# A change to a kernel

A Trainium2 kernel in Tile. Each change is traced through the code before it is run; then its result is given, and at the end why.

## The kernel

This version passes the check below. Parts that the changes do not touch are left out, as marked.

~~~python
from contextlib import ExitStack
import concourse.bass as bass
import concourse.tile as tile
from concourse import mybir
from concourse.masks import make_identity, make_upper_triangular
from concourse._compat import with_exitstack
F32 = mybir.dt.float32
F16 = mybir.dt.float16
I32 = mybir.dt.int32
U32 = mybir.dt.uint32
AF = mybir.ActivationFunctionType
ALU = mybir.AluOpType
AX = mybir.AxisListType
LN_EPS = 1e-5
TOPK = 4
# ... lines 16 to 18 left out
def kernel_body(
# ... lines 20 to 22 left out
    WsT: bass.AP,
    bs: bass.AP,
    WiT: bass.AP,
# ... lines 26 to 28 left out
    WgT: bass.AP,
# ... lines 30 to 38 left out
    w2sT: bass.AP,
    out: bass.AP,
):
    nc = tc.nc
    B, S, D = x.shape
    N = AT.shape[0]
    E = gwT.shape[1]
    I = w2T.shape[1]
    P = 128
    NC = D // P
    NG = 4
    J = B * S // (NG * P)
    L = 32
    CH = P * J // L
    T = 2 * P
    PARTS = ((0,), (1, 2), (3,))
    PART = {g: p for p, gs in enumerate(PARTS) for g in gs}
    JT = [len(gs) * J for gs in PARTS]
    RP = [len(gs) * J * P for gs in PARTS]
# ... lines 58 to 64 stand in the diff
    keep = ctx.enter_context(tc.tile_pool(name="keep", bufs=4))
    work = ctx.enter_context(tc.tile_pool(name="work", bufs=2))
    small = ctx.enter_context(tc.tile_pool(name="small", bufs=1))
    ps_gu = ctx.enter_context(tc.tile_pool(name="ps_gu", bufs=2, space=bass.MemoryType.PSUM))
    ps_y = ctx.enter_context(tc.tile_pool(name="ps_y", bufs=2, space=bass.MemoryType.PSUM))
    ps_t = ctx.enter_context(tc.tile_pool(name="ps_t", bufs=2, space=bass.MemoryType.PSUM))
    ps_r = ctx.enter_context(tc.tile_pool(name="ps_r", bufs=1, space=bass.MemoryType.PSUM))
    ps_b = ctx.enter_context(tc.tile_pool(name="ps_b", bufs=1, space=bass.MemoryType.PSUM))
    dram = ctx.enter_context(tc.tile_pool(name="dram", bufs=1, space=bass.MemoryType.DRAM))
    ctx.enter_context(tc.manual_schedule())
    def quarter(t, g):
        half = S // 2
        return t[g // 2, (g % 2) * half : (g % 2 + 1) * half, :].rearrange("(p j) d -> p j d", j=J)
    def rows_of(g):
        return xs[PART[g]].rearrange("(g p j) d -> p g j d", p=P, j=J)[:, PARTS[PART[g]].index(g)]
    xs, ys, scattered = {}, {}, {}
    for h in range(len(PARTS)):
        xs[h] = dram.tile([RP[h], D], F32, tag=f"xs{h}", name=f"xs_{h}")
        ys[h] = dram.tile([TOPK * RP[h] + NT[h] * P, D], F32, tag=f"ys{h}", name=f"ys_{h}")
        scattered[h] = []
    xn = {}
    def load_x(g):
        xn[g] = keep.tile([P, J, D], F32, tag="xn", name=f"xn_{g}", bufs=2)
        for j in range(0, J, 2):
            nc.sync.dma_start(out=xn[g][:, j : j + 2, :], in_=quarter(x, g)[:, j : j + 2, :])
    warm = const.tile([P, 1], F32, name="warm")
# ... lines 91 to 114 stand in the diff
    nc.gpsimd.memset(ones, 1.0)
    iota_i = const.tile([P, E], I32, name="iota_i")
    nc.gpsimd.iota(iota_i, pattern=[[1, E]], base=0, channel_multiplier=0)
    iota_s = const.tile([P, P], F16, name="iota_s")
    nc.gpsimd.iota(iota_s, pattern=[[1, P]], base=0, channel_multiplier=0,
                   allow_small_or_imprecise_dtypes=True)
    val = const.tile([P, JM, TOPK], F32, name="val")
    nc.gpsimd.iota(val, pattern=[[P * J, JM // J], [1, J], [0, TOPK]], base=1,
                   channel_multiplier=J, allow_small_or_imprecise_dtypes=True)
    spare = const.tile([P, NM], F32, name="spare")
    nc.gpsimd.iota(spare, pattern=[[P, NM]], base=0, channel_multiplier=1,
                   allow_small_or_imprecise_dtypes=True)
    kth = const.tile([P, TOPK], F32, name="kth")
    nc.gpsimd.iota(kth, pattern=[[1, TOPK]], base=0, channel_multiplier=0,
                   allow_small_or_imprecise_dtypes=True)
    iota_p = const.tile([P, 1], F32, name="iota_p")
    nc.gpsimd.iota(iota_p, pattern=[[1, 1]], base=0, channel_multiplier=1,
                   allow_small_or_imprecise_dtypes=True)
    before = const.tile([P, P], F32, name="before")
    make_upper_triangular(nc, before, diag=False)
    going = {}
    for n in sorted(set(JT)):
        going[n] = const.tile([P, E, n], F32, name=f"going_{n}")
        nc.gpsimd.memset(going[n], 1.0)
        nc.gpsimd.memset(going[n][:, :, 0:1], 0.0)
    u_tok = const.tile([P, J, NG, 32], F32, name="u_tok")
    nc.gpsimd.memset(u_tok, 0.0)
    nc.gpsimd.memset(u_tok[:, :, :, ONE : ONE + 1], 40.0)
    a_bd = const.tile([P, P], F32, name="a_bd")
    nc.gpsimd.memset(a_bd, 0.0)
    h_in = const.tile([P, CH], F32, name="h_in")
# ... lines 146 to 152 stand in the diff
    w13 = const.tile([P, E, NC, 2 * I], F32, name="w13")
    w2 = const.tile([P, E, D], F32, name="w2")
    wob = const.tile([P, D], F32, name="wob")
    def load_experts():
        for e in range(0, E, 4):
            for c in range(NC):
                nc.sync.dma_start(
                    out=w13[:, e : e + 4, c, :],
                    in_=w13T[e : e + 4, c * P : (c + 1) * P, :].rearrange("e p f -> p e f"),
                )
            nc.sync.dma_start(
                out=w2[:, e : e + 4, :], in_=w2T[e : e + 4].rearrange("e p f -> p e f")
            )
    def load_others():
        nc.sync.dma_start(out=w13s, in_=w13sT.rearrange("(c p) f -> p c f", p=P))
        nc.sync.dma_start(out=w2s, in_=w2sT)
        for g in range(NG):
# ... lines 170 to 195 stand in the diff
                pb[:, at : at + w], lhsT=ones[0:1, :], rhs=brow[:, at : at + w],
# ... lines 197 to 203 stand in the diff
        mv = small.tile([P, J, 2], F32, tag="mv", name=f"mv_{g}")
        for j in range(J):
# ... lines 206 to 212 stand in the diff
        rs2[g] = rs[:, 1, :]
        nc.vector.tensor_scalar_add(v[:, 0, :], mv[:, :, 1], LN_EPS)
        nc.vector.reciprocal(t[:, 0, :], v[:, 0, :])
        nc.vector.tensor_mul(v[:, 1, :], t[:, 0, :], mv[:, :, 1])
        nc.vector.tensor_scalar_add(v[:, 1, :], v[:, 1, :], LN_EPS)
        bits = small.tile([P, 2, J], I32, tag="bits", name=f"bits_{g}")
# ... lines 219 to 236 stand in the diff
        for c in range(NC):
            for b in range(2):
# ... lines 239 to 320 stand in the diff
            for jj in range(j, j + 4):
# ... lines 322 to 328 stand in the diff
        for k in range(TOPK):
            nc.vector.tensor_tensor(
# ... lines 331 to 340 stand in the diff
        nc.tensor.matmul(pr[:, 0:E], lhsT=before, rhs=rows, start=True, stop=True)
        nc.tensor.matmul(pr[:, E : 2 * E], lhsT=ones, rhs=rows, start=True, stop=True)
        pos = small.tile([P, E, jt], F32, tag="pos", name=f"pos_{h}")
        nc.vector.tensor_tensor_scan(
# ... lines 345 to 351 stand in the diff
        nt = small.tile([P, E], F32, tag="nt", name=f"nt_{h}")
        nc.vector.tensor_copy(nt, ci)
        end = small.tile([P, 1, E], F32, tag="end", name=f"end_{h}")
        nc.vector.tensor_tensor_scan(end[:, 0, :], ones[:, 0:E], nt, 0.0, ALU.mult, ALU.add)
        off = small.tile([P, E, 1], F32, tag="off", name=f"off_{h}")
        nc.vector.tensor_sub(off[:, :, 0], end[:, 0, :], nt)
        nc.vector.scalar_tensor_tensor(
            off[:, :, 0], off[:, :, 0], float(P), pr[:, 0:E], ALU.mult, ALU.add
        )
# ... lines 361 to 372 stand in the diff
        nc.vector.tensor_copy(slot, sf)
        sa = small.tile([P, jt * TOPK], I32, tag="sa", name=f"sa_{h}")
        nc.vector.tensor_single_scalar(sa, slot, P.bit_length() - 1, op=ALU.logical_shift_right)
        fa = small.tile([P, jt * TOPK], F32, tag="fa", name=f"fa_{h}")
# ... lines 377 to 383 stand in the diff
            hot_b = work.tile([P, TOPK, P], F16, tag="hot_b", name=f"hot_b_{h}_{j}", bufs=3)
            hot_a = work.tile([P, TOPK, ntile], F16, tag="hot_a", name=f"hot_a_{h}_{j}", bufs=3)
            for k in range(TOPK):
                c = j * TOPK + k
                nc.vector.tensor_scalar(
                    hot_b[:, k, :], iota_s, fb[:, c : c + 1], None, ALU.is_equal
                )
                nc.vector.tensor_scalar(
                    hot_a[:, k, :], iota_s[:, 0:ntile], fa[:, c : c + 1], va[:, c : c + 1],
                    ALU.is_equal, ALU.mult,
                )
            for k in range(TOPK):
                nc.tensor.matmul(
# ... lines 397 to 403 stand in the diff
        nc.vector.tensor_scalar(rows_in[h], tok, -1.0, 0.0, ALU.add, ALU.max)
        te = small.tile([P, E], F32, tag="te", name=f"te_{h}")
        nc.vector.tensor_tensor(te, iota_p.broadcast_to([P, E]), end[:, 0, :], ALU.is_ge)
        tf = small.tile([P, 1], F32, tag="tf", name=f"tf_{h}")
        nc.vector.tensor_reduce(tf, te, AX.X, ALU.add)
        pe = ps_t.tile([P, 512], F32, tag="xt", name=f"pe_{h}")
        nc.tensor.matmul(pe[0:1, 0:ntile], lhsT=tf, rhs=ident[:, 0:ntile], start=True, stop=True)
        texp[h] = keep.tile([1, ntile], I32, tag="texp", name=f"texp_{h}")
# ... lines 412 to 418 stand in the diff
            kth.unsqueeze(1).broadcast_to([P, ntile, TOPK]), ALU.is_gt, ALU.mult,
        )
        cho = small.tile([P, ntile], F32, tag="cho", name=f"cho_{h}")
        nc.vector.tensor_reduce(cho, ch, AX.X, ALU.add)
        nc.vector.scalar_tensor_tensor(cho, tok, float(TOPK), cho, ALU.mult, ALU.add)
        free = small.tile([P, ntile], F32, tag="free", name=f"free_{h}")
        nc.vector.tensor_scalar_add(free, spare[:, 0:ntile], float(TOPK * RP[h] + TOPK))
        nc.vector.scalar_tensor_tensor(free, tok, 0.0, free, ALU.is_equal, ALU.mult)
        rows_out[h] = keep.tile([P, ntile], I32, tag="rows_out", name=f"rows_out_{h}", bufs=3)
# ... lines 428 to 444 stand in the diff
    miss = const.tile([P, 1], F32, name="miss")
    n_miss = const.tile([1, 1], I32, name="n_miss")
    per = P // CH
    def at(t, s):
        return t[:, s % J, s // J :: per]
    def run(first):
# ... lines 451 to 457 stand in the diff
                pr, lhsT=a_bd, rhs=(h_in if s == 0 else at(H, s - 1)), start=True, stop=True
            )
# ... lines 460 to 466 stand in the diff
        for g in (1, 3):
            nc.vector.tensor_copy(
                h_in[32 * g : 32 * (g + 1), 0:1], end[32 * (g - 1) : 32 * g, CH - 1 : CH]
            )
    def recurrence():
        for jj in range(0, J, 4):
            pu = ps_t.tile([P, 512], F32, tag="xt", name=f"pu_{jj}")
# ... lines 474 to 484 stand in the diff
        nc.vector.tensor_reduce(miss, ne, AX.X, ALU.add)
# ... lines 486 to 492 stand in the diff
            skip_runtime_bounds_check_because="a count of P * CH comparisons",
        )
        with tc.If(r > 0):
# ... lines 496 to 506 stand in the diff
            skip_runtime_bounds_check_because="a sum of comparisons, at most E - 1",
        )
        return got if isinstance(got, (list, tuple)) else [got]
    def gather(h, t, rows):
        nc.gpsimd.indirect_dma_start(
            out=rows, out_offset=None, in_=xs[h],
            in_offset=bass.IndirectOffsetOnAxis(ap=rows_in[h][:, t : t + 1], axis=0),
        )
    def scatter(h, t, rows):
        ins = nc.gpsimd.indirect_dma_start(
            out=ys[h], out_offset=bass.IndirectOffsetOnAxis(ap=rows_out[h][:, t : t + 1], axis=0),
            in_=rows, in_offset=None,
        )
        tc.declare_no_dep(ins.ins, group=f"scatter{h}", reason="rows differ")
        tc.add_to_no_dep_group(f"scatter{h}", ins.ins)
        scattered[h].append(ins.ins)
    def move_rows(n_out, n_in):
        if 0 <= n_in < len(pairs):
            xrow[n_in] = work.tile([P, 2, D], F32, tag="xrow", name=f"xrow_{n_in}", bufs=4)
        for i in range(2):
            if 0 <= n_out < len(pairs):
                h, t = pairs[n_out]
                scatter(h, t + i, yrow[n_out][:, i, :])
            if 0 <= n_in < len(pairs):
                h, t = pairs[n_in]
                gather(h, t + i, xrow[n_in][:, i, :])
            elif 0 <= n_out < len(pairs):
                nc.gpsimd.memset(tick, 0.0)
    def turn_in(n):
        pt = ps_t.tile([P, NC, 2, P], F32, tag="xt", name=f"xt_{n}")
        for c in range(NC):
            for i in range(2):
                nc.tensor.transpose(pt[:, c, i, :], xrow[n][:, i, c * P : (c + 1) * P], ident)
        xT[n] = work.tile([P, NC, 2, P], F32, tag="xT", name=f"xT_{n}")
        nc.scalar.copy(xT[n], pt)
    def first(n):
        h, t = pairs[n]
        if t % AHEAD == 0:
            m = min(AHEAD, MT[h] - t)
            for i, e in enumerate(experts_of(h, t, m)):
                eid[h, t + i] = e
        gu = ps_gu.tile([P, 2, 2 * I], F32, tag="gu", name=f"gu_{n}")
        for i in range(2):
            for c in range(NC):
                nc.tensor.matmul(
                    gu[:, i, :], lhsT=xT[n][:, c, i, :],
# ... lines 553 to 568 stand in the diff
        for i in range(2):
            nc.tensor.matmul(
                y[:, i, :], lhsT=hid[n][:, i, :], rhs=w2[:, bass.ds(eid[h, t + i], 1), :],
                start=True, stop=True,
            )
        yrow[n] = work.tile([P, 2, D], F32, tag="yrow", name=f"yrow_{n}", bufs=3)
        nc.scalar.copy(yrow[n], y)
    def rest(h):
        r = nc.values_load(
            used[h][0:1, 0:1], min_val=0, max_val=NT[h],
            skip_runtime_bounds_check_because="a sum of tile counts, at most NT",
        )
        with tc.If(r > MT[h]):
            for t in range(MT[h], NT[h]):
                e = experts_of(h, t, 1)[0]
                xr = small.tile([P, D], F32, tag="r_row", name=f"r_row_{h}_{t}")
                gather(h, t, xr)
                pt = ps_r.tile([P, NC, P], F32, tag="rec", name=f"r_xt_{h}_{t}")
                for c in range(NC):
                    nc.tensor.transpose(pt[:, c, :], xr[:, c * P : (c + 1) * P], ident)
                xt = small.tile([P, NC, P], F32, tag="r_t", name=f"r_t_{h}_{t}")
                nc.scalar.copy(xt, pt)
                gu = ps_r.tile([P, 2 * I], F32, tag="rec", name=f"r_gu_{h}_{t}")
                for c in range(NC):
                    nc.tensor.matmul(
                        gu, lhsT=xt[:, c, :], rhs=w13[:, bass.ds(e, 1), c, :],
                        start=(c == 0), stop=(c == NC - 1),
                    )
                hh = small.tile([P, D], F32, tag="r_row", name=f"r_hh_{h}_{t}")
                nc.scalar.activation(hh[:, 0:I], gu[:, 0:I], AF.Silu)
                nc.vector.tensor_mul(hh[:, 0:I], gu[:, I : 2 * I], hh[:, 0:I])
                ph = ps_r.tile([P, P], F32, tag="rec", name=f"r_ph_{h}_{t}")
                nc.tensor.transpose(ph, hh[:, 0:I], ident)
                hT = small.tile([P, NC, P], F32, tag="r_t", name=f"r_hT_{h}_{t}")
                nc.vector.tensor_copy(hT[:, 0, :], ph)
                y = ps_r.tile([P, D], F32, tag="rec", name=f"r_y_{h}_{t}")
                nc.tensor.matmul(
                    y, lhsT=hT[:, 0, :], rhs=w2[:, bass.ds(e, 1), :], start=True, stop=True
                )
# ... lines 608 to 635 stand in the diff
        def load(j):
            y4[j] = work.tile([P, TOPK, D], F32, tag="y4", name=f"y4_{g}_{j}")
            ins = nc.sync.dma_start(
                out=y4[j],
                in_=ys[h][0 : TOPK * RP[h], :].rearrange(
                    "(g p j k) d -> p g j k d", p=P, j=J, k=TOPK
                )[:, gi, j],
            )
            for sins in scattered[h]:
                tc.add_manual_dep(
                    ins.ins, sins.name,
                    mybir.DependencyInfo(mybir.DependencyClass.Sync, mybir.DependencyReason.DATA),
                    reason="all results of the part are scattered",
# ... lines 649 to 655 stand in the diff
            py = ps_y.tile([P, 2, D], F32, tag="y", name=f"ysh_{g}_{j}")
            for b in range(2):
                nc.tensor.matmul(
                    py[:, b, :], lhsT=hhs[g][:, (j + b) * P : (j + b + 1) * P], rhs=w2s,
# ... lines 660 to 683 stand in the diff
    def all_of(part):
        for _ in part:
# ... lines 686 to 751 stand in the diff
    import numpy as _np
    import concourse.bacc as _bacc
    import concourse.tile as _tile
    from concourse import mybir as _mybir
    from concourse.bass_utils import run_bass_kernel_spmd as _run
    def arr(name):
        return _np.asarray(inputs[name])
    laid = {
        "x": arr("L0_attn_x"),
        "WsT": arr("L0_attn_Ws").T,
        "bs": arr("L0_attn_bs")[None, :],
        "WiT": arr("L0_attn_Wi").T,
        "bi": arr("L0_attn_bi")[None, :],
        "WoT": arr("L0_attn_Wo").T,
        "bo": arr("L0_attn_bo")[None, :],
        "WgT": arr("L0_attn_Wg").T,
        "bg": arr("L0_attn_bg")[None, :],
        "ln_w": arr("L0_attn_ln_w")[:, None],
        "ln_b": arr("L0_attn_ln_b")[:, None],
        "AT": arr("L0_attn_A").T,
        "gwT": arr("L0_ffn_gate_w").T,
# ... lines 773 to 775 left out
        "w13sT": arr("L0_ffn_w13_s").T,
        "w2sT": arr("L0_ffn_w2_s").T,
# ... lines 778 to 784 left out
    for i, (shape, dtype) in enumerate(_OUTS):
# ... lines 786 to 792 left out
~~~

## The check

Each version is built for the chip and then run in the instruction-level simulator with its race detector on. The run must end, and the outputs must be finite and agree with the reference within bounds. A version can fail by a data race, a semaphore race, a deadlock, NaN or inf, wrong values, a read of memory that it has not written, or a refusal by the build. The simulator fills memory that was never written with NaN and refuses most reads of bytes that still belong to an earlier tile. Tile gives a tile its slot at its first write; tiles of one tag take their slots in the order in which the code first writes them, while other ready work may be reordered; a deadlock over slots is found when the kernel is built.

## Change 1, to the kernel above

~~~diff
--- before.py
+++ after.py
@@ -58,7 +58,6 @@
     NT = [jt * TOPK + E for jt in JT]
     MT = [40, 74, 40]
     JM, NM = max(JT), max(NT)
-    CAT = D + E + N
     ONE = N
     assert B == 2 and NC == 2 and I == P and J == 8 and N == 16 and max(RP) <= 2048
     const = ctx.enter_context(tc.tile_pool(name="const", bufs=1))
@@ -91,24 +90,26 @@
     nc.vector.memset(warm, 0.0)
     nc.scalar.activation(warm, warm, AF.Silu)
     load_x(0)
-    raw = work.tile([P, NC, CAT], F32, tag="yt", name="raw")
     gw = const.tile([P, NC, E], F32, name="gw")
     nc.scalar.dma_start(out=gw, in_=gwT.rearrange("(c p) e -> p c e", p=P))
     gbb = const.tile([P, E], F32, name="gbb")
     nc.scalar.dma_start(out=gbb, in_=gb.broadcast_to([P, E]))
-    load_x(1)
     lnw = const.tile([P, NC, 1], F32, name="lnw")
     nc.scalar.dma_start(out=lnw, in_=ln_w.rearrange("(c p) o -> p c o", p=P))
+    wsw = const.tile([P, NC, N], F32, name="wsw")
+    nc.scalar.dma_start(out=wsw, in_=WsT.rearrange("(c p) n -> p c n", p=P))
+    wiw = const.tile([P, NC, N], F32, name="wiw")
+    nc.scalar.dma_start(out=wiw, in_=WiT.rearrange("(c p) n -> p c n", p=P))
+    load_x(1)
     lnb = const.tile([P, NC, 1], F32, name="lnb")
     nc.scalar.dma_start(out=lnb, in_=ln_b.rearrange("(c p) o -> p c o", p=P))
-    nc.scalar.dma_start(out=raw[:, :, 0:D], in_=WgT.rearrange("(c p) e -> p c e", p=P))
-    nc.scalar.dma_start(out=raw[:, :, D + E : CAT], in_=WsT.rearrange("(c p) n -> p c n", p=P))
-    wiw = const.tile([P, NC, N], F32, name="wiw")
-    nc.scalar.dma_start(out=wiw, in_=WiT.rearrange("(c p) n -> p c n", p=P))
+    wg = const.tile([P, NC, D], F32, name="wg")
+    nc.scalar.dma_start(out=wg, in_=WgT.rearrange("(c p) e -> p c e", p=P))
     brow = const.tile([1, D + 2 * N], F32, name="brow")
     nc.scalar.dma_start(out=brow[:, 0:D], in_=bg)
     nc.scalar.dma_start(out=brow[:, D : D + N], in_=bs)
     nc.scalar.dma_start(out=brow[:, D + N : D + 2 * N], in_=bi)
+    gin = const.tile([P, NC, E + N], F32, name="gin")
     ident = const.tile([P, P], F32, name="ident")
     make_identity(nc, ident)
     ones = const.tile([P, P], F32, name="ones")
@@ -146,7 +147,6 @@
     nc.gpsimd.memset(h_in, 0.0)
     tick = const.tile([1, 1], F32, name="tick")
     iota = const.tile([P, 1, E], F32, name="iota")
-    wcat = const.tile([P, NC, CAT], F32, name="wcat")
     bcat = const.tile([P, D + N], F32, name="bcat")
     w13s = const.tile([P, NC, 2 * I], F32, name="w13s")
     w2s = const.tile([P, D], F32, name="w2s")
@@ -170,26 +170,22 @@
             nc.sync.dma_start(out=a_bd[32 * g : 32 * g + N, 32 * g : 32 * g + N], in_=AT)
             nc.sync.dma_start(out=wob[32 * g : 32 * g + N, :], in_=WoT)
             nc.sync.dma_start(out=wob[32 * g + ONE : 32 * g + ONE + 1, :], in_=bo)
+    def input_weights():
+        nc.vector.tensor_copy(gin[:, :, 0:E], gw)
+        nc.vector.tensor_add(wsw, wsw, wiw)
+        for c in range(NC):
+            nc.vector.tensor_scalar_mul(gin[:, c, E : E + N], wsw[:, c, :], lnw[:, c, :])
     def weights():
-        nc.vector.tensor_add(raw[:, :, D + E : CAT], raw[:, :, D + E : CAT], wiw)
         nc.vector.tensor_add(brow[:, D : D + N], brow[:, D : D + N], brow[:, D + N : D + 2 * N])
-        yield
-        for c in range(NC):
-            nc.vector.tensor_scalar_mul(wcat[:, c, 0:D], raw[:, c, 0:D], lnw[:, c, :])
-            nc.vector.tensor_copy(wcat[:, c, D : D + E], gw[:, c, :])
-            nc.vector.tensor_scalar_mul(
-                wcat[:, c, D + E : CAT], raw[:, c, D + E : CAT], lnw[:, c, :]
-            )
-            yield
-        lnb_r = work.tile([P, NC, P], F32, tag="yrow", name="lnb_r", bufs=3)
+        lnb_r = work.tile([P, NC, P], F32, tag="xm", name="lnb_r")
         for c in range(NC):
             nc.vector.tensor_scalar_mul(lnb_r[:, c, :], ones, lnb[:, c, :])
-        yield
+        yield 0.6
         pb = ps_t.tile([P, 512], F32, tag="xt", name="pb")
-        for lo, w, at in ((0, D, 0), (D + E, N, D)):
+        for rhs, w, at in ((wg, D, 0), (wsw, N, D)):
             for c in range(NC):
                 nc.tensor.matmul(
-                    pb[:, at : at + w], lhsT=lnb_r[:, c, :], rhs=raw[:, c, lo : lo + w],
+                    pb[:, at : at + w], lhsT=lnb_r[:, c, :], rhs=rhs[:, c, :],
                     start=(c == 0), stop=False,
                 )
             nc.tensor.matmul(
@@ -197,7 +193,9 @@
                 start=False, stop=True,
             )
         nc.vector.tensor_copy(bcat, pb[:, 0 : D + N])
-        yield
+        for c in range(NC):
+            nc.vector.tensor_scalar_mul(wg[:, c, :], wg[:, c, :], lnw[:, c, :])
+        yield 1.0
     gate, hhs, sc, rs2, xnT = {}, {}, {}, {}, {}
     def norms(g):
         st = small.tile([P, J, 6], F32, tag="st", name=f"st_{g}")
@@ -206,7 +204,7 @@
             nc.vector.bn_stats(st[:, j, :], xn[g][:, j, :])
             nc.vector.bn_aggr(mv[:, j, :], st[:, j, :])
             if j % 2:
-                yield
+                yield 1.1
         v = small.tile([P, 2, J], F32, tag="v", name=f"v_{g}")
         t = small.tile([P, 2, J], F32, tag="t", name=f"t_{g}")
         rs = small.tile([P, 2, J], F32, tag="rs", name=f"rs_{g}", bufs=4)
@@ -219,18 +217,19 @@
         nc.vector.tensor_single_scalar(bits, v.bitcast(I32), 1, op=ALU.logical_shift_right)
         nc.vector.tensor_scalar(rs.bitcast(I32), bits, -1.0, RSQRT_GUESS, ALU.mult, ALU.add)
         for _ in range(3):
+            yield 0.4
             nc.vector.tensor_mul(t, v, rs)
             nc.vector.tensor_mul(t, t, rs)
             nc.vector.tensor_scalar(t, t, -0.5, 1.5, ALU.mult, ALU.add)
             nc.vector.tensor_mul(rs, rs, t)
-        yield
+        yield 0.4
         for j in range(J):
             nc.vector.tensor_scalar(
                 xn[g][:, j, :], xn[g][:, j, :], mv[:, j, 0:1], rs[:, 0, j : j + 1],
                 ALU.subtract, ALU.mult,
             )
             if j % 2:
-                yield
+                yield 0.7
         nc.sync.dma_start(out=rows_of(g), in_=xn[g])
     def turn_x(g, jj):
         pt = ps_t.tile([P, NC, T], F32, tag="xt", name=f"pt_{g}_{jj}")
@@ -239,82 +238,101 @@
                 nc.tensor.transpose(
                     pt[:, c, b * P : (b + 1) * P], xn[g][:, jj + b, c * P : (c + 1) * P], ident
                 )
-        xnT[g, jj] = work.tile([P, NC, T], F32, tag="xnT", name=f"xnT_{g}_{jj}", bufs=4)
+        xnT[g, jj] = work.tile([P, NC, T], F32, tag="xnT", name=f"xnT_{g}_{jj}")
         nc.scalar.copy(xnT[g, jj], pt)
     def scores_of(g):
         h, r = PART[g], PARTS[PART[g]].index(g) * J
         if r == 0:
             sc[h] = small.tile([P, JT[h], E], F32, tag="sc", name=f"sc_{h}")
         return sc[h][:, r : r + J, :]
-    def router_first(g):
-        pg = ps_b.tile([P, J, E], F32, tag="tab", name=f"pg_{g}")
+    us = {}
+    def front(g):
+        pg = ps_b.tile([P, J, E + N], F32, tag="tab", name=f"pg_{g}")
         turn_x(g, 0)
+        yield 0.5
         for jj in range(0, J, 2):
             if jj + 2 < J:
                 turn_x(g, jj + 2)
+                yield 0.5
             for b in range(2):
                 for c in range(NC):
                     nc.tensor.matmul(
                         pg[:, jj + b, :], lhsT=xnT[g, jj][:, c, b * P : (b + 1) * P],
-                        rhs=gw[:, c, :], start=(c == 0), stop=(c == NC - 1),
+                        rhs=gin[:, c, :], start=(c == 0), stop=(c == NC - 1),
                     )
-        nc.scalar.activation(scores_of(g), pg, AF.Tanh, scale=0.5)
-    def project(g, scores):
+            yield 0.4
+        nc.scalar.activation(scores_of(g), pg[:, :, 0:E], AF.Tanh, scale=0.5)
+        us[g] = small.tile([P, J, N], F32, tag="us", name=f"us_{g}", bufs=NG)
+        nc.scalar.copy(us[g], pg[:, :, E : E + N])
+        yield 0.2
+    def inputs(g):
+        nc.vector.tensor_mul(us[g], us[g], rs2[g].unsqueeze(2).broadcast_to([P, J, N]))
+        nc.vector.tensor_add(
+            u_tok[:, :, g, 0:N], us[g], bcat[:, D : D + N].unsqueeze(1).broadcast_to([P, J, N])
+        )
+        yield 0.5
+    def project(g):
         gate[g] = keep.tile([P, J, D], F32, tag="gate", name=f"gate_{g}")
         hhs[g] = keep.tile([P, J * P], F32, tag="hhs", name=f"hhs_{g}")
-        sm = small.tile([P, J, E + N], F32, tag="sm", name=f"sm_{g}")
-        if scores:
-            turn_x(g, 0)
-            yield
-        for jj in range(0, J, 2):
-            if scores and jj + 2 < J:
-                turn_x(g, jj + 2)
-                yield
-            xT = xnT[g, jj]
+        rows, xT = {}, {}
+        def load(j):
+            rows[j] = work.tile([P, 2, D], F32, tag="xm", name=f"xp_{g}_{j}")
+            nc.sync.dma_start(out=rows[j], in_=rows_of(g)[:, j : j + 2, :])
+        def turned(j):
+            pt = ps_t.tile([P, NC, T], F32, tag="xt", name=f"pp_{g}_{j}")
+            for c in range(NC):
+                for b in range(2):
+                    nc.tensor.transpose(
+                        pt[:, c, b * P : (b + 1) * P], rows[j][:, b, c * P : (c + 1) * P], ident
+                    )
+            xT[j] = work.tile([P, NC, T], F32, tag="xpT", name=f"xpT_{g}_{j}")
+            nc.scalar.copy(xT[j], pt)
+        load(0)
+        load(2)
+        yield 0.1
+        turned(0)
+        yield 0.6
+        for j in range(0, J, 2):
             for b in range(2):
-                pc = ps_y.tile([P, 512], F32, tag="y", name=f"pc_{g}_{jj}_{b}")
+                pc = ps_y.tile([P, 512], F32, tag="y", name=f"pc_{g}_{j}_{b}")
                 for c in range(NC):
                     nc.tensor.matmul(
-                        pc[:, 0:CAT], lhsT=xT[:, c, b * P : (b + 1) * P], rhs=wcat[:, c, :],
+                        pc[:, 0:D], lhsT=xT[j][:, c, b * P : (b + 1) * P], rhs=wg[:, c, :],
                         start=(c == 0), stop=(c == NC - 1),
                     )
-                nc.scalar.copy(sm[:, jj + b, :], pc[:, D:CAT])
+                yield 0.9
                 nc.vector.scalar_tensor_tensor(
-                    gate[g][:, jj + b, :], pc[:, 0:D], rs2[g][:, jj + b : jj + b + 1],
+                    gate[g][:, j + b, :], pc[:, 0:D], rs2[g][:, j + b : j + b + 1],
                     bcat[:, 0:D], ALU.mult, ALU.add,
                 )
-                yield
-            gu = ps_gu.tile([P, 2, T], F32, tag="gu", name=f"gus_{g}_{jj}")
+            hh = hhs[g][:, j * P : (j + 2) * P]
             for i in range(2):
+                gu = ps_gu.tile([P, 512], F32, tag="gu", name=f"gus_{g}_{j}_{i}")
                 for c in range(NC):
                     nc.tensor.matmul(
-                        gu[:, i, :], lhsT=w13s[:, c, i * I : (i + 1) * I], rhs=xT[:, c, :],
+                        gu[:, 0:T], lhsT=w13s[:, c, i * I : (i + 1) * I], rhs=xT[j][:, c, :],
                         start=(c == 0), stop=(c == NC - 1),
                     )
-            hh = hhs[g][:, jj * P : (jj + 2) * P]
-            nc.scalar.activation(hh, gu[:, 0, :], AF.Silu)
-            nc.vector.tensor_mul(hh, gu[:, 1, :], hh)
-            yield
-        if scores:
-            nc.scalar.activation(scores_of(g), sm[:, :, 0:E], AF.Tanh, scale=0.5)
-        us = small.tile([P, J, N], F32, tag="us", name=f"us_{g}")
-        nc.vector.tensor_mul(us, sm[:, :, E : E + N], rs2[g].unsqueeze(2).broadcast_to([P, J, N]))
-        nc.vector.tensor_add(
-            u_tok[:, :, g, 0:N], us, bcat[:, D : D + N].unsqueeze(1).broadcast_to([P, J, N])
-        )
-        yield
-        for j in range(0, J, 4):
+                if i == 0:
+                    nc.scalar.activation(hh, gu[:, 0:T], AF.Silu)
+                yield 0.9
+            nc.vector.tensor_mul(hh, gu[:, 0:T], hh)
             nc.scalar.activation(
-                gate[g][:, j : j + 4, :], gate[g][:, j : j + 4, :], AF.Tanh, scale=0.5
+                gate[g][:, j : j + 2, :], gate[g][:, j : j + 2, :], AF.Tanh, scale=0.5
             )
-            yield
+            if j + 2 < J:
+                turned(j + 2)
+                if j + 4 < J:
+                    load(j + 4)
+            yield 0.8
     wk, texp, used, rows_in, rows_out = {}, {}, {}, {}, {}
+    routed = set()
     def route(h):
         s, jt, ntile = sc[h], JT[h], NT[h]
         nc.vector.tensor_scalar(s, s, 0.5, 0.5, ALU.mult, ALU.add)
         bia = small.tile([P, jt, E], F32, tag="bia", name=f"bia_{h}")
         nc.vector.tensor_add(bia, s, gbb.unsqueeze(1).broadcast_to([P, jt, E]))
-        yield
+        yield 0.05 * jt
         m8 = small.tile([P, jt, 8], F32, tag="m8", name=f"m8_{h}")
         i8 = small.tile([P, jt, 8], U32, tag="i8", name=f"i8_{h}")
         for j in range(0, jt, 4):
@@ -322,7 +340,7 @@
                 nc.vector.max(m8[:, jj, :], bia[:, jj, :])
             for jj in range(j, j + 4):
                 nc.vector.max_index(i8[:, jj, :], m8[:, jj, :], bia[:, jj, :])
-            yield
+            yield 1.0
         f8 = small.tile([P, jt, 8, 1], F32, tag="f8", name=f"f8_{h}")
         nc.vector.tensor_copy(f8[:, :, :, 0], i8)
         oh = work.tile([P, jt, TOPK, E], F32, tag="y4", name=f"oh_{h}")
@@ -331,10 +349,11 @@
                 oh[:, :, k, :], f8[:, :, k, :].broadcast_to([P, jt, E]),
                 iota.broadcast_to([P, jt, E]), ALU.is_equal,
             )
-        yield
+            if k % 2:
+                yield 0.05 * jt
         mask = small.tile([P, E, jt], F32, tag="mask", name=f"mask_{h}")
         nc.vector.tensor_reduce(mask, oh.rearrange("p j k e -> p e j k"), AX.X, ALU.add)
-        yield
+        yield 0.07 * jt
         rows = small.tile([P, E], F32, tag="rows", name=f"rows_{h}")
         nc.vector.tensor_reduce(rows, mask, AX.X, ALU.add)
         pr = ps_t.tile([P, 512], F32, tag="xt", name=f"pr_{h}")
@@ -345,7 +364,6 @@
             pos.rearrange("p e j -> p (e j)"), going[jt].rearrange("p e j -> p (e j)"),
             mask.rearrange("p e j -> p (e j)"), 0.0, ALU.mult, ALU.add,
         )
-        yield
         ci = small.tile([P, E], I32, tag="ci", name=f"ci_{h}")
         nc.vector.tensor_scalar_add(ci, pr[:, E : 2 * E], float(P - 1))
         nc.vector.tensor_single_scalar(ci, ci, P.bit_length() - 1, op=ALU.logical_shift_right)
@@ -361,12 +379,12 @@
         nc.vector.scalar_tensor_tensor(
             pos, pos, -1.0, off.broadcast_to([P, E, jt]), ALU.add, ALU.add
         )
-        yield
+        yield 2.0
         tmp = work.tile([P, jt, TOPK, E], F32, tag="y4", name=f"tmp_{h}")
         nc.vector.tensor_mul(
             tmp, oh, pos.rearrange("p e j -> p j e").unsqueeze(2).broadcast_to([P, jt, TOPK, E])
         )
-        yield
+        yield 0.07 * jt
         sf = small.tile([P, jt * TOPK], F32, tag="sf", name=f"sf_{h}")
         nc.vector.tensor_reduce(sf.rearrange("p (j k) -> p j k", k=TOPK), tmp, AX.X, ALU.add)
         slot = small.tile([P, jt * TOPK], I32, tag="slot", name=f"slot_{h}")
@@ -377,7 +395,7 @@
         nc.vector.tensor_copy(fa, sa)
         fb = small.tile([P, jt * TOPK], F32, tag="fb", name=f"fb_{h}")
         nc.vector.scalar_tensor_tensor(fb, fa, -float(P), sf, ALU.mult, ALU.add)
-        yield
+        yield 0.1 * jt
         ptab = ps_b.tile([P, TOPK, ntile], F32, tag="tab", name=f"ptab_{h}")
         va = val.rearrange("p j k -> p (j k)")
         for j in range(jt):
@@ -397,7 +415,7 @@
                     ptab[:, k, :], lhsT=hot_b[:, k, :], rhs=hot_a[:, k, :],
                     start=(j == 0 and k == 0), stop=(j == jt - 1 and k == TOPK - 1),
                 )
-            yield
+            yield 1.4
         tok = small.tile([P, ntile], F32, tag="tok", name=f"tok_{h}")
         nc.vector.tensor_reduce(tok, ptab.rearrange("p k t -> p t k"), AX.X, ALU.add)
         rows_in[h] = keep.tile([P, ntile], I32, tag="rows_in", name=f"rows_in_{h}", bufs=3)
@@ -412,7 +430,7 @@
         nc.vector.tensor_scalar_min(texp[h], pe[0:1, 0:ntile], float(E - 1))
         used[h] = keep.tile([1, 1], I32, tag="used", name=f"used_{h}")
         nc.vector.tensor_copy(used[h], end[0:1, 0, E - 1 : E])
-        yield
+        yield 1.0
         ch = small.tile([P, ntile, TOPK], F32, tag="ch", name=f"ch_{h}")
         nc.vector.scalar_tensor_tensor(
             ch, ptab.rearrange("p k t -> p t k"), 0.0,
@@ -428,17 +446,18 @@
         nc.vector.scalar_tensor_tensor(
             rows_out[h], cho, -float(TOPK), free, ALU.add, ALU.add
         )
-        yield
+        routed.add(h)
+        yield 1.5
         wk[h] = keep.tile([P, jt, TOPK], F32, tag="wk", name=f"wk_{h}")
         nc.vector.tensor_mul(tmp, oh, s.unsqueeze(2).broadcast_to([P, jt, TOPK, E]))
-        yield
+        yield 0.07 * jt
         nc.vector.tensor_reduce(wk[h], tmp, AX.X, ALU.add)
         den = small.tile([P, jt], F32, tag="den", name=f"den_{h}")
         nc.vector.tensor_reduce(den, wk[h], AX.X, ALU.add)
         nc.vector.reciprocal(den, den)
         nc.vector.tensor_scalar_mul(den, den, ROUTE_SCALE)
         nc.vector.tensor_mul(wk[h], wk[h], den.unsqueeze(2).broadcast_to([P, jt, TOPK]))
-        yield
+        yield 0.07 * jt + 0.4
     U = u_tok.rearrange("p j g n -> p j (g n)")
     H = const.tile([P, J, P], F32, name="H")
     end1 = const.tile([P, CH], F32, name="end1")
@@ -451,7 +470,7 @@
         for s in range(L):
             if first and s == 0:
                 nc.scalar.activation(at(H, 0), at(U, 0), AF.Tanh)
-                yield
+                yield 1.0
                 continue
             pr = ps_r.tile([P, CH], F32, tag="rec", name="pr")
             nc.tensor.matmul(
@@ -460,7 +479,7 @@
             hs = small.tile([P, CH], F32, tag="hs", name="hs", bufs=2)
             nc.vector.tensor_add(hs, pr, at(U, s))
             nc.scalar.activation(at(H, s), hs, AF.Tanh)
-            yield
+            yield 1.0
     def hand_on():
         end = at(H, L - 1)
         nc.vector.tensor_copy(h_in[:, 1:CH], end[:, 0 : CH - 1])
@@ -474,11 +493,11 @@
             for j in range(jj, jj + 4):
                 nc.tensor.transpose(pu[:, (j - jj) * P : (j - jj + 1) * P], U[:, j, :], ident)
             nc.vector.tensor_copy(U[:, jj : jj + 4, :], pu.rearrange("p (j t) -> p j t", j=4))
-            yield
+            yield 1.0
         yield from run(True)
         hand_on()
         nc.vector.tensor_copy(end1, at(H, L - 1))
-        yield
+        yield 1.0
         yield from run(False)
         ne = small.tile([P, CH], F32, tag="ne", name="ne")
         nc.vector.tensor_tensor(ne, end1, at(H, L - 1), ALU.not_equal)
@@ -486,7 +505,7 @@
         pn = ps_r.tile([P, CH], F32, tag="rec", name="pn")
         nc.tensor.matmul(pn[0:1, 0:1], lhsT=miss, rhs=ones[:, 0:1], start=True, stop=True)
         nc.vector.tensor_copy(n_miss, pn[0:1, 0:1])
-        yield
+        yield 1.0
     def general():
         r = nc.values_load(
             n_miss[0:1, 0:1], min_val=0, max_val=P * CH,
@@ -496,11 +515,11 @@
             with tc.For_i(0, 2 * CH, 1):
                 hand_on()
                 all_of(run(False))
-        yield
+        yield 1.0
     PE = [mybir.EngineType.PE]
     AHEAD = 8
     pairs = [(h, t) for h in range(len(PARTS)) for t in range(0, MT[h], 2)]
-    eid, xrow, xT, hid, yrow = {}, {}, {}, {}, {}
+    eid, xrow, xT, gus, hid, yrow = {}, {}, {}, {}, {}, {}
     def experts_of(h, t, n):
         _, got = nc.values_load_multi_w_load_instructions(
             texp[h][0:1, t : t + n], engines=PE, min_val=0, max_val=E - 1,
@@ -553,16 +572,17 @@
                     rhs=w13[:, bass.ds(eid[h, t + i], 1), c, :],
                     start=(c == 0), stop=(c == NC - 1),
                 )
-        hh = work.tile([P, 2, I], F32, tag="hh", name=f"hh_{n}")
-        nc.scalar.activation(hh, gu[:, :, 0:I], AF.Silu)
-        nc.vector.tensor_mul(hh, gu[:, :, I : 2 * I], hh)
-        hid[n] = hh
+        hid[n] = work.tile([P, 2, I], F32, tag="hh", name=f"hh_{n}")
+        nc.scalar.activation(hid[n], gu[:, :, 0:I], AF.Silu)
+        gus[n] = gu
+    def times(n):
+        nc.vector.tensor_mul(hid[n], gus[n][:, :, I : 2 * I], hid[n])
     def turn(n):
         ph = ps_t.tile([P, 2, P], F32, tag="xt", name=f"ph_{n}")
         for i in range(2):
             nc.tensor.transpose(ph[:, i, :], hid[n][:, i, :], ident)
         hid[n] = work.tile([P, 2, P], F32, tag="hT", name=f"hT_{n}")
-        nc.vector.tensor_copy(hid[n], ph)
+        nc.scalar.copy(hid[n], ph)
     def second(n):
         h, t = pairs[n]
         y = ps_y.tile([P, 2, D], F32, tag="y", name=f"y_{n}")
@@ -608,28 +628,30 @@
                 yr = small.tile([P, D], F32, tag="r_row", name=f"r_yr_{h}_{t}")
                 nc.vector.tensor_copy(yr, y)
                 scatter(h, t, yr)
-        yield
+        yield 1.0
     def gated(g):
         xm = {}
         def load(j):
             xm[j] = work.tile([P, 2, D], F32, tag="xm", name=f"xm_{g}_{j}")
             nc.sync.dma_start(out=xm[j], in_=rows_of(g)[:, j : j + 2, :])
         load(0)
-        yield
+        load(2)
+        yield 0.1
         for j in range(0, J, 2):
-            if j + 2 < J:
-                load(j + 2)
             po = ps_y.tile([P, 2, D], F32, tag="y", name=f"po_{g}_{j}")
             for b in range(2):
                 nc.tensor.matmul(
                     po[:, b, :], lhsT=H[32 * g : 32 * g + ONE + 1, j + b, :],
                     rhs=wob[32 * g : 32 * g + ONE + 1, :], start=True, stop=True,
                 )
+            yield 0.9
             o = gate[g][:, j : j + 2, :]
             nc.vector.scalar_tensor_tensor(o, o, 1.0, po, ALU.add, ALU.mult)
-            yield
+            yield 0.8
             nc.vector.scalar_tensor_tensor(o, o, 0.5, xm[j], ALU.mult, ALU.add)
-            yield
+            if j + 4 < J:
+                load(j + 4)
+            yield 0.8
     def finish(g):
         h, gi = PART[g], PARTS[PART[g]].index(g)
         y4, xr = {}, {}
@@ -649,7 +671,7 @@
                 )
         load(0)
         load(1)
-        yield
+        yield 0.1
         for j in range(0, J, 2):
             xr = work.tile([P, 2, D], F32, tag="xr", name=f"xr_{g}_{j}")
             nc.sync.dma_start(out=xr, in_=quarter(x, g)[:, j : j + 2, :])
@@ -660,24 +682,24 @@
                     start=True, stop=True,
                 )
             yt = work.tile([P, 2, D], F32, tag="yt", name=f"yt_{g}_{j}")
-            for b in range(2):
-                jt = gi * J + j + b
-                for k in range(TOPK):
+            yield 0.9
+            for k in range(TOPK):
+                for b in range(2):
                     nc.vector.scalar_tensor_tensor(
-                        yt[:, b, :], y4[j + b][:, k, :], wk[h][:, jt, k : k + 1],
+                        yt[:, b, :], y4[j + b][:, k, :], wk[h][:, gi * J + j + b, k : k + 1],
                         py[:, b, :] if k == 0 else yt[:, b, :], ALU.mult, ALU.add,
                     )
-                    if k == 1:
-                        yield
+                if k < TOPK - 1:
+                    yield 1.0
+            for b in range(2):
                 if j + b + 2 < J:
                     load(j + b + 2)
-                yield
             nc.scalar.activation(yt, yt, AF.Silu)
-            yield
+            yield 1.0
             nc.vector.tensor_mul(yt, gate[g][:, j : j + 2, :], yt)
             nc.vector.tensor_add(xr, yt, xr)
             nc.sync.dma_start(out=quarter(out, g)[:, j : j + 2, :], in_=xr)
-            yield
+            yield 1.2
     def chain(*parts):
         for part in parts:
             yield from part
@@ -686,66 +708,71 @@
             pass
     nc.vector.tensor_copy(iota[:, 0, :], iota_i)
     all_of(norms(0))
+    input_weights()
     load_experts()
     load_others()
-    router_first(0)
+    all_of(front(0))
     all_of(route(0))
-    GAPS = 4
     LEAD = 3
+    LAG = 5
     starts = [sum(MT[:h]) // 2 for h in range(len(PARTS))]
-    def steps(part):
-        part = iter(part)
-        def step():
-            for _ in part:
-                return True
-            return False
-        return step
-    done = set()
+    now = [-1]
+    done = {""}
     def mark(name):
         done.add(name)
         return
         yield
-    def after(name, n_slot=None):
-        while not (name in done if n_slot is None else now[0] >= n_slot):
-            yield
-    now = [0]
     def load_next(g):
         load_x(g)
         return
         yield
-    lanes = [
-        steps(chain(
-            weights(), project(0, False), load_next(2), norms(1), project(1, True), load_next(3),
-            norms(2), project(2, True), route(1), norms(3), project(3, True), mark("u"),
-            route(2), mark("routed"), after("rec"),
-            gated(0), rest(0), finish(0), gated(1), gated(2), gated(3),
-            after("", starts[2] + 5), rest(1), finish(1), finish(2),
-        )),
-        steps(chain(after("u"), recurrence(), general(), mark("rec"))),
-    ]
-    due = {starts[1] - LEAD: "part 1", starts[2] - LEAD: "part 2"}
-    def gap(times=1):
-        for _ in range(times):
-            for lane in lanes:
-                lane()
+    def after(name, slot=0):
+        while name not in done or now[0] < slot:
+            yield None
+    class Lane:
+        def __init__(self, pace, *parts):
+            self.part, self.pace, self.credit, self.over = chain(*parts), pace, 0.0, False
+        def gap(self):
+            self.credit = min(self.credit + self.pace, 2.5)
+            while self.credit > 0 and not self.over:
+                weight = next(self.part, "over")
+                if weight == "over":
+                    self.over = True
+                elif weight is None:
+                    break
+                else:
+                    self.credit -= weight
+    routing = Lane(
+        1.0, norms(1), front(1), load_next(3), norms(2), front(2), weights(), route(1), mark("1"),
+        norms(3), front(3), inputs(0), inputs(1), inputs(2), inputs(3), mark("u"),
+        route(2), mark("2"),
+    )
+    filling = Lane(
+        0.5, after("1"), project(0), project(1), project(2), project(3), after("rec"), after("2"),
+        gated(0), rest(0), finish(0), gated(1), gated(2), gated(3),
+        after("", starts[2] + LAG + 2), rest(1), finish(1), finish(2),
+    )
+    stepping = Lane(1.0, after("u"), recurrence(), general(), mark("rec"))
+    lanes = [routing, filling, stepping]
+    load_x(2)
     for n in range(LEAD):
         move_rows(-1, n)
-    for n in range(len(pairs) + 4):
+    for n in range(len(pairs) + LAG):
         now[0] = n
-        n_in = n + LEAD
-        if n_in < len(pairs):
-            h, t = pairs[n_in]
-            while h not in rows_out:
-                lanes[0]()
-        move_rows(n - 4, n_in)
-        for lag, stage in enumerate((turn_in, first, turn, second)):
-            if 0 <= n - lag < len(pairs):
-                stage(n - lag)
-            gap()
-            if n < starts[1] - LEAD or lag % 2:
-                gap()
-    while lanes[0]():
-        pass
+        while n + LEAD < len(pairs) and pairs[n + LEAD][0] not in routed:
+            routing.gap()
+        move_rows(n - LAG, n + LEAD)
+        for lag, stages in enumerate(((turn_in,), (first,), (turn, times), (second,))):
+            for stage in stages:
+                m = n - lag + (stage == times)
+                if 0 <= m < len(pairs):
+                    stage(m)
+            for lane in lanes:
+                lane.gap()
+    while not filling.over:
+        now[0] += 1
+        for lane in lanes:
+            lane.gap()
     all_of(chain(rest(2), finish(3)))
 _OUTS = [((2, 2048, 256), "float32")]
 def kernel(**inputs):
~~~

### Trace

1. Hunks in order.
- 58: `CAT` removed.
- 91: `raw` (tag yt) removed; const `wsw`, `wg`, `gin` added; `load_x(1)` moved.
- 146: `wcat` removed.
- 170/197: `input_weights()` new; `lnb_r` moves to tag xm; `wg` scaled in place.
- 206/219: yields only.
- 239: xnT bufs 4 to 2; `front` (pg [P,J,E+N], tag tab), `inputs`, `us` bufs 4; `project` reloads `xs` through tags xm, xpT; gu tiles [P,512].
- 322 to 496: weighted yields; `routed`.
- 553: `times` split from `first`; hT copy moves to ScalarE.
- 608: `gated` load order. 649/660: `finish` loop order.
- 686: three credit lanes, LAG 5, `load_x(2)` before the loop.

2. Constants. D=256, J=8, JT=[8,16,8], pairs 20+37+20=77, starts=[0,20,57]. E is not printed. NT[1]=64+E must reach MT[1]=74. With const `w13` at E·2048 B and `w2` at E·1024 B per partition, E=32 costs 96 KiB and E=64 costs 192 KiB, which leaves no room beside keep's 48 KiB of gate and hhs. E is at most about 32.

3. PSUM size. `pg` is 8·(32+16)·4 = 1536 B, inside one bank; `ptab` [4,96] is also 1536 B. Each `pg[:, jj+b, :]` group finishes c=0,1 before the next start, so the bank-wide clear of bits (the Trainium skill, "PSUM — Partial Sum Buffer") costs no partial sum. `pb` groups at columns 0:256 and 256:272 are sequential as well. Banks stay 2+2+2+1+1=8.

4. SBUF. Added: wsw 128, wg 2048, gin 384, xpT 2·2048, us 3·512 more. Removed: wcat 2432, two xnT slots 4096, yt shrinks from 2432 to 2048 twice, sm 1536. At E = 32 the net is slightly negative.

5. Values. `input_weights` forms wsw=Ws+Wi, and gin holds gw and wsw·lnw, written before `front(0)`. `weights` reads `wsw` (unscaled) and `wg` in the bias matmuls, then scales `wg`; that write follows the reads in trace order. `weights()` precedes `mark("1")`, and `project` sits behind `after("1")`. `inputs` reads `bcat` after `weights`. Each new name has its writer first.

6. xn, bufs 2. xn_0, xn_1 load early; `load_x(2)` follows `front(0)`, the last reader of xn_0. `load_next(3)` follows `front(1)`. xnT with 2 slots: turn_x(0), turn_x(2), matmuls 0, then turn_x(4) reuses slot 0 after its readers. `sc` bufs 1: sc_2 is written in `front(3)` after `route(1)`. `rs` and `us` hold four slots for four groups. The tab bank runs pg_0, ptab_0, pg_1, pg_2, ptab_1, pg_3, ptab_2, each read out before the next write.

7. Pipeline order. In iteration n: turn_in(n), first(n-1), turn(n-2), times(n-1), second(n-3). m for `times` is n-2+1; times(m) comes at n=m+1, turn(m) at n=m+2. hh, hT, xT need two slots each. yrow bufs 3: written n=m+3, scattered n=m+5; at iteration n the scatter of n-5 precedes second(n-3), so at most three are live. xrow bufs 4: gathered n-3, read at n. Last pair 76 is scattered at n=81, inside range(82).

8. Do lane tiles held over a yield exceed two slots? Tag gu: between first(m) and times(m) lies one gap. Project's gu for i=0 is read by Silu before its yield; the one for i=1 is held over `yield 0.9` until the `tensor_mul`. Test of three live tiles: main A (lag 1), project i=0 B, project i=1 C in the same gap. That needs credit above 0.9 after the previous step; filling gains 0.5 per gap and every step in the loop costs at least 0.6, so credit at gap start is at most 0.5, except at entry with 2.5: load 0.1, turned 0.6, pc 0.9, pc 0.9 leaves about 0.0, at most one more step (i=0). Two gu tiles never arise in one gap.

9. How long is C held? Credit c in (0,0.5] falls to c-0.9 in (-0.9,-0.4]; resumption takes one or two gaps. One main `first` at most falls inside. If C is made in the gap after `first`, A and C are live; `times` frees A next; no further gu write comes within two gaps. If C is made earlier, first's tile takes the other slot, whose holders were read earlier. Two suffice. Tag y (`pc`, `po`, `py`): `pc` and `po` held two gaps at most, main `y` is copied at once. `py` in `finish` is held over 0.9 until k=0, same bound.

10. Tag xt: all uses are copied out before a yield, except `pr` in `route`: the removed yield keeps it inside one step, and `pb` is copied at once. `pe` is read before its yield. No hold crosses a gap.

11. Tag xm: lnb_r dies in `weights`. Project: load 0, 2; turned 0; at the end of j=0, turned 2, load 4; j=2: turned 4, load 6; j=4: turned 6. Two live at most. xpT: xT[j+2] written after xT[j]'s matmuls. `gated`: load(j+4) follows the read of xm[j]. `rows_of(g)` was written in `norms(g)`; project(3) needs norms(3) traced first.

12. Is that so? After mark("1"), routing spends on norms(3) 4.4+1.2+0.4+2.8=8.8 at pace 1.0, about 9 gaps. Each project costs 0.7+4·4.4=18.3 at pace 0.5, about 36 gaps. project(3) starts some 105 gaps later, so `xs[2]` and `rs2[3]` exist. The forced `routing.gap()` loop: for h=1 at n=17, route(1) completes before mark("1"). For h=2 at n=54 routing has long ended: after mark("1") it needs 8.8+3.8+2+about 22 = 37 gaps, n≈27.

13. Tag y4, two slots: route holds oh and tmp to its end. `finish(0)` is behind `after("2")`, so no third tile arrives while route(2) lives. `rest` inside `tc.If` uses tag rec after `after("rec")`. `general` holds control flow; tiles held across it (gu between first and times, `pc`) have slots already. The If body uses rec and hs only, by the printed lines.

14. Scatter completeness. finish(0) needs pair 19 scattered at n=24; projects start near n≈13 to 17 and take 146 gaps, ending near n≈50. finish(1) waits for now ≥ 57+5+2=64; pair 56 is scattered at n=61. finish(3) follows the loop. `rest(h)` scatters precede each `finish`, so `scattered[h]` is full when the manual deps are drawn.

15. Operands. `nc.scalar.copy(hid[n], ph)` reads PSUM into SBUF, legal. `tensor_mul(hh, gu[:, 0:T], hh)` has one PSUM input and `gu` names i=1. ScalarE and VectorE readers of gu are serialised by Tile. In `finish`, k=0 reads `py[:, b, :]` for both b first; y4 reloads follow k=3. Consecutive gpsimd scatters keep a gather or `tick` between them.

16. Weighing. No certain fault emerged. The riskiest access is project's i=1 gu tile held across a yield beside the main tile; `nc.vector.tensor_mul(hh, gu[:, 0:T], hh)` within two gaps and `times` one gap after `first` keep it to two slots. A slot deadlock is the residual possibility. The forecast is a pass.

Verdict before the run: it passes the check (chance of passing: 77 in 100).

### Result

The version passed the check.

## Why change 1 passed

A near version deadlocked:

~~~text
DeadlockException: Deadlock detected!
Tile us_2_957 (needed by I-958, InstTensorCopy from kernel.py::267) is waiting for a slot of tag 'us' of pool 'small' (bufs=2); all of that tag's slots are held by us_0_300, us_1_723.
Tile ph_5_1034 (needed by I-1035, InstMatmult from kernel.py::583) is waiting for a slot of tag 'xt' of pool 'ps_t' (bufs=2); all of that tag's slots are held by ph_4_962, xt_7_1004.
If the tiles on a line above must be live at the same time, raise bufs= for their tag or give some of them another tag.
  line 815, in kernel: with _tile.TileContext(nc) as tc:
~~~

From that version to this one (the hunks that bear on the fault; 4 others are left out):

~~~diff
--- before.py
+++ after.py
@@ -264,5 +263,5 @@
             yield 0.4
         nc.scalar.activation(scores_of(g), pg[:, :, 0:E], AF.Tanh, scale=0.5)
-        us[g] = small.tile([P, J, N], F32, tag="us", name=f"us_{g}", bufs=2)
+        us[g] = small.tile([P, J, N], F32, tag="us", name=f"us_{g}", bufs=NG)
         nc.scalar.copy(us[g], pg[:, :, E : E + N])
         yield 0.2
~~~

The change splits the writer of `us` from its readers. `front(g)` writes it with `nc.scalar.copy(us[g], pg[:, :, E : E + N])`, and only `inputs(g)` reads it. `front(0)` runs before the loop, and the routing lane traces `front(1)`, `front(2)` and `front(3)` before `inputs(0)`. All four tiles are therefore live together. Before the change `us` was written and read in one step of `project`, so one slot of `small` sufficed.

The line that keeps it right is `tag="us", name=f"us_{g}", bufs=NG`, with `NG = 4`. The rule comes from the message: tiles of a tag that must be live at the same time need that many `bufs`.

The near version had `bufs=2`. Its message shows `us_2_957` waiting while `us_0_300` and `us_1_723` hold both slots. The message does not print the whole cycle. Likely the stalled copy keeps `pg_2` in the one `tab` slot, so `route(1)` cannot write `ptab_1` and VectorE never reaches `inputs(0)`. The second line is likely a consequence: `ph_4_962` and `xt_7_1004` are freed by `nc.scalar.copy` in `turn` and `turn_in`, on the stalled engine. Four other hunks also differ, and no run of that version with only `bufs=NG` changed is shown. Tile found the deadlock while building, so no program existed.

On a chip. No chip run of this version is shown, and a pass in the simulator leaves that open.

The trace in hindsight. Step 6 decided it: "`rs` and `us` hold four slots for four groups". Steps 2 to 4 rested on a guessed E of 32, which is not printed; with it, step 4 recounts to 8192 B added and 8832 B removed. Step 12 recounts to 8.8, 18.3 and 36.9. Step 16 ranked the held `gu` tile as the riskiest access, whereas the near version failed on `us`, which got one sentence and no count against the lane order. The pass settles the residual doubt about a slot deadlock and the fit in SBUF and PSUM.

To carry over. When a change moves a tile's reader out of the step that writes it, walk the traced order and count how many tiles of that tag are written before the first one is read for the last time. If those tiles must be live at the same time, that count must not exceed the tag's `bufs`.
